# A change to a kernel

A Trainium2 kernel in raw Bass for eight cores. Each change is traced through the code before it is run; then its result is given, and at the end why.

## The inputs

From the reference program:

~~~python
kernel_name = 'mk_prb_d1_jaxref_1024_64761f'
def setup_inputs(seed: int = 0):
    np.random.seed(seed)
    _w = jnp.asarray
    def _L0_attn_setup():
        import jax, jax.numpy as jnp
        import numpy as np
        key = jax.random.key(seed)
        ks = jax.random.split(key, 5)
        B, T, D = (4, 4096, 1024)
        x = jax.random.normal(ks[0], (B, T, D), dtype=jnp.float32)
        Wqkv = jax.random.normal(ks[1], (D, 3 * D), dtype=jnp.float32) * D ** (-0.5)
        bqkv = jax.random.normal(ks[2], (3 * D,), dtype=jnp.float32) * 0.02
        Wout = jax.random.normal(ks[3], (D, D), dtype=jnp.float32) * D ** (-0.5)
        bout = jax.random.normal(ks[4], (D,), dtype=jnp.float32) * 0.02
        return {'x': x, 'Wqkv': Wqkv, 'bqkv': bqkv, 'Wout': Wout, 'bout': bout}
    _L0_attn_in = _L0_attn_setup()
    def _L0_ffn_setup():
        import jax, jax.numpy as jnp
        import numpy as np
        D_IN, D_HID = (1024, 4096)
        def _ternary(key, shape):
            return jax.random.randint(key, shape, -1, 2).astype(jnp.float32)
        def _tlin(x, w, s):
            return jnp.einsum('bsi,oi->bso', x, w) * s
        key = jax.random.key(seed)
        ks = jax.random.split(key, 12)
        inv = lambda fan: 1.0 / np.sqrt(fan).astype(np.float32)
        return {'x': jax.random.normal(ks[0], (4, 2048, D_IN), dtype=jnp.float32), 'w1_w': _ternary(ks[1], (D_HID, D_IN)), 'w1_s': jax.random.uniform(ks[2], (D_HID,), dtype=jnp.float32) * inv(D_IN), 'w2_w': _ternary(ks[3], (D_HID, D_IN)), 'w2_s': jax.random.uniform(ks[4], (D_HID,), dtype=jnp.float32) * inv(D_IN), 'h1_w': _ternary(ks[5], (D_HID, D_HID)), 'h1_s': jax.random.uniform(ks[6], (D_HID,), dtype=jnp.float32) * inv(D_HID), 'h2_w': _ternary(ks[7], (D_HID, D_HID)), 'h2_s': jax.random.uniform(ks[8], (D_HID,), dtype=jnp.float32) * inv(D_HID), 'w3_w': _ternary(ks[9], (D_IN, D_HID)), 'w3_s': jax.random.uniform(ks[10], (D_IN,), dtype=jnp.float32) * inv(D_HID)}
    _L0_ffn_in = _L0_ffn_setup()
    _d = {
        "L0_attn_x": _L0_attn_in["x"],
        "L0_attn_Wqkv": _L0_attn_in["Wqkv"],
        "L0_attn_bqkv": _L0_attn_in["bqkv"],
        "L0_attn_Wout": _L0_attn_in["Wout"],
        "L0_attn_bout": _L0_attn_in["bout"],
        "L0_ffn_w1_w": _L0_ffn_in["w1_w"],
        "L0_ffn_w1_s": _L0_ffn_in["w1_s"],
        "L0_ffn_w2_w": _L0_ffn_in["w2_w"],
        "L0_ffn_w2_s": _L0_ffn_in["w2_s"],
        "L0_ffn_h1_w": _L0_ffn_in["h1_w"],
        "L0_ffn_h1_s": _L0_ffn_in["h1_s"],
        "L0_ffn_h2_w": _L0_ffn_in["h2_w"],
        "L0_ffn_h2_s": _L0_ffn_in["h2_s"],
        "L0_ffn_w3_w": _L0_ffn_in["w3_w"],
        "L0_ffn_w3_s": _L0_ffn_in["w3_s"],
    }
    _x0 = _d["L0_attn_x"]
    _d["L0_attn_x"] = jax.random.normal(jax.random.fold_in(jax.random.key(seed), 1), (4, 4096, 1024), dtype=_x0.dtype)
    del _x0
    return _d
~~~

## The kernel

This version passes the check below. Parts that the changes do not touch are left out, as marked.

~~~python
import numpy as np
import ml_dtypes
import concourse.bass as bass
import concourse.mybir as mybir
from concourse.bass_utils import run_bass_kernel_spmd
from contextlib import ExitStack
F32 = mybir.dt.float32
BF16 = mybir.dt.bfloat16
F16 = mybir.dt.float16
AF = mybir.ActivationFunctionType
ALU = mybir.AluOpType
B, T, D, H = 4, 4096, 1024, 4096
NCORES = 8
TT = 1024
DC = D // 128
HC = H // 128
EPS = 1e-5
f32 = np.float32
NCH = 32
ROWLEN = 1028
# ... lines 21 to 27 stand in the diff
LAYER_GROUPS = [16, 16, 4]
LAYER_BASE = [0, 16, 32]
NG = 36
OPERAND = [
    {1: 0, 2: 2, 3: 5, 4: 6, 5: 1, 6: 3, 7: 4},
    {1: 7, 2: 9, 3: 10, 4: 3, 5: 8, 6: 0, 7: 1},
    {1: 2, 2: 4, 3: 6, 4: 0, 5: 5, 6: 7, 7: 8},
]
RESULT = [{11: 7, 12: 8, 21: 9, 22: 10}, {11: 2, 12: 5, 21: 4, 22: 6}]
NR = 9
WO_TILES = {u: [] for u in range(16)}
for n, u in enumerate([1, 2, 3, 4, 5, 5, 6, 7, 8, 8, 9, 10, 11, 11, 12, 13]):
    WO_TILES[u].append(n)
class Ring:
    def __init__(self):
        self.items = []
        self.at = {}
    def add(self, key):
        self.at[key] = len(self.items)
        self.items.append(key)
def ring_order():
    ring = Ring()
    for u in range(4):
        ring.add(("q", 0, u))
    for u in (3, 2, 1, 0):
        ring.add(("v", 0, u))
    ring.add(("bias", 0, 0))
    for t in range(2):
        for u in range(16):
            ring.add(("w1", t, u))
            ring.add(("w2", t, u))
            ring.add(("sw", t, u))
        for g in range(NG):
            for part in ("S1", "A11", "A21", "A22", "A12"):
                ring.add((part, t, g))
    return ring
def row_width(i):
    return (DC - i) * 128 + 1
def indent(i):
    return INDENT if row_width(i) % 512 == 1 else 0
def row_parts(i):
    ends = [e for e in range(512 - indent(i), row_width(i), 512)] + [row_width(i)]
    return list(zip([0] + ends, ends))
def psum_order():
    place, before, last = {}, {}, {}
    def use(key, *banks):
        place[key] = banks
        before[key] = []
        for b in banks:
            if last.get(b) is not None and last[b] not in before[key]:
                before[key].append(last[b])
# ... lines 79 to 95 stand in the diff
        use(("row", 0, i), *banks)
    use(("kv", 0, 0), 2, 3)
    n = 0
    for m, j in enumerate(KV_ORDER):
        for kind in ("Y", "Z") if j else ("Y",):
            use((kind, 0, j), *pair((0, 2, 3)[n % 3]))
            n += 1
    use(("chain", 0, 0), 0, 1)
    use(("chain", 0, 1), 2, 3)
    use(("second", 0, 0), 4, 5)
    use(("fifth", 0, 0), 6, 7)
    return place, before
def build_program():
    nc = bass.Bass("TRN2", target_bir_lowering=False, dynamic_dma_scratch_size=4096)
    x_hbm = nc.dram_tensor("x_fm", [D, T // 2], F32, kind="ExternalInput").ap()
    xt_hbm = nc.dram_tensor("x_tm", [T, D], F32, kind="ExternalInput").ap()
    bias_h = nc.dram_tensor("bias_kv", [128, 2048], F32, kind="ExternalInput").ap()
    wqkv = nc.dram_tensor("wqkv_t", [12, 128, 2048], F32, kind="ExternalInput").ap()
    wkt = nc.dram_tensor("wkt", [4, 128, 2052], F32, kind="ExternalInput").ap()
    wout = nc.dram_tensor("wout_t", [4, 128, 2048], F32, kind="ExternalInput").ap()
    w1 = nc.dram_tensor("w1_t", [16, 128, 2048], F32, kind="ExternalInput").ap()
    w2 = nc.dram_tensor("w2_t", [16, 128, 2048], F32, kind="ExternalInput").ap()
    h1 = nc.dram_tensor("h1_t", [64, 128, 2048], F32, kind="ExternalInput").ap()
    h2 = nc.dram_tensor("h2_t", [64, 128, 2048], F32, kind="ExternalInput").ap()
    w3 = nc.dram_tensor("w3_t", [16, 128, 2048], F32, kind="ExternalInput").ap()
    consts = nc.dram_tensor("consts", [128, 168], F32, kind="ExternalInput").ap()
    ones_h = nc.dram_tensor("ones_eye", [128, 384], F16, kind="ExternalInput").ap()
    out_h = nc.dram_tensor("out_fm", [D, T // 2], F32, kind="ExternalOutput").ap()
    part_h = nc.dram_tensor("part_fm", [D, T // 2], F32).ap()
    xn1_h = nc.dram_tensor("xn1", [128, DC * TT], F16).ap()
    RING = ring_order()
    PLACE, BEFORE = psum_order()
    with ExitStack() as ctx:
# ... lines 129 to 137 left out
        ps = en(nc.psum_tensor("ps", [128, 4096], F32))
        BK, BV, BO, S1C, S2C, H1C, H2C, S3C = 8, 16, 24, 32, 64, 96, 128, 160
        def block(b, lo=0, n=8192):
            return blk[:, b * 8192 + lo:b * 8192 + lo + n]
        def chunk(b, c, n=1):
            return block(b, c * 512, n * 512)
        def f32_at(b, lo, n):
            return block(b, lo // 2, 2 * n).bitcast(F32)
        def at(lo, n):
            return blk[:, lo:lo + n]
# ... lines 148 to 151 left out
        xs = [at(lo, 2048).bitcast(F32) for lo in (33024, 35072, 37120, 39168, 51456, 53504, 65552, 67600)]
        xT = [at(lo, 1024) for lo in (45856, 46880, 47904, 48928, 69648, 70672)]
# ... lines 154 to 161 left out
        mv, rstd, nmr, nsq, root = (small[:, lo:lo + n] for lo, n in ((0, 64), (64, 32), (96, 32), (128, 32), (160, 32)))
        bn = [small[:, 192 + 12 * j:204 + 12 * j] for j in range(2)]
        rsum, bias_sq = small[:, 216:217], small[:, 217:218]
        rsum_h = at(57088, 2)[:, 0:1]
        mrow = {}
        lo = 41216
        for i in range(DC):
            mrow[i] = at(lo, row_width(i))
            lo += row_width(i) + 1
        pbuf = [[at(lo + n * 1024, 1024) for n in range(2)] for lo in (45856, 47904, 52480)]
        qbuf = [block(7), block(8)]
        xn_buf = [block(9), block(10)]
        xo = [f32_at(10, j * 4096, TT) for j in range(4)]
        wo_sb = [block(3, u * 2048, 2048) for u in range(4)]
        temps = {"a": (ta[:, :], tb[:, :], tu[:, :]),
                 "b": tuple(at(51456 + j * 1024, 1024).bitcast(F32) for j in range(3))}
        x_sums = [block(4), block(10)]
        pt = [f32_at(1, j * 2048, 512) for j in range(8)]
        ot = [f32_at(3, j * 2048, 512) for j in range(8)]
        def sil(t, q):
            lo = 6144 + (11, 12, 21, 22).index(q) * 512
            return x_sums[t][:, lo:lo + 512]
        def x_part(c, h):
            return xn_buf[0].rearrange("p (c t) -> p c t", c=DC)[:, c:c + 4, h * 512:(h + 1) * 512]
        def x_sum(t, n):
            return x_sums[t][:, (n - 2) * 2048:(n - 1) * 2048].rearrange("p (c t) -> p c t", c=4)
        def rows(buf, c, n=TT):
            return buf[:, c * n:(c + 1) * n]
        def slot(pos, n=2048):
            return ring[:, (pos % NR) * 2048:(pos % NR) * 2048 + n]
# ... lines 192 to 203 stand in the diff
        s_x = [sem(f"s_x{j}") for j in range(NXS)]
# ... lines 205 to 211 stand in the diff
        s_xo = [sem(f"s_xo{j}") for j in range(4)]
        s_po = [sem(f"s_po{j}") for j in range(4)]
        s_save = sem("s_save")
        s_load = sem("s_load")
        s_pt = [sem(f"s_pt{j}") for j in range(8)]
        s_ot = [sem(f"s_ot{j}") for j in range(8)]
        s_nrm, s_wo, s_row, s_Y, s_Z, s_kv = sem("s_nrm"), sem("s_wo"), sem("s_row"), sem("s_Y"), sem("s_Z"), sem("s_kv")
        s_mm = {kind: sem("s_mm_" + kind) for kind in ("k", "q")}
        s_W = {k: sem(f"s_W{k}") for k in range(1, 8)}
        s_first, s_u2, s_U3 = sem("s_first"), sem("s_u2"), sem("s_U3")
        s_d = {q: sem(f"s_d{q}") for q in (11, 12, 22)}
        s_sil = {q: sem(f"s_sil{q}") for q in (11, 12, 21, 22)}
        s_h = {q: sem(f"s_h{q}") for q in (11, 12, 21, 22)}
        s_ws, s_xT, s_wot = sem("s_ws"), sem("s_xT"), sem("s_wot")
        s_P = {k: sem(f"s_P{k}") for k in range(1, 8)}
        s_take, s_sqq, s_xt, s_mrow = sem("s_take"), sem("s_sqq"), sem("s_xt"), sem("s_mrow")
        s_vln, s_rstd, s_kln, s_root = sem("s_vln"), sem("s_rstd"), sem("s_kln"), sem("s_root")
        s_qln, s_rq = sem("s_qln"), sem("s_rq")
        s_a = sem("s_a")
        s_g = {q: sem(f"s_g{q}") for q in (11, 12, 21, 22)}
        s_bn, s_ag, s_nmr, s_xr, s_kp = (sem(n) for n in ("s_bn", "s_ag", "s_nmr", "s_xr", "s_kp"))
        s_rs, s_rsh, s_py, s_pz, s_p = sem("s_rs"), sem("s_rsh"), sem("s_py"), sem("s_pz"), sem("s_p")
        s_fold = sem("s_fold")
        s_diag, s_kvc = sem("s_diag"), sem("s_kvc")
        s_qs, s_qk, s_add = sem("s_qs"), sem("s_qk"), sem("s_add")
        s_S = {n: sem(f"s_S{n}") for n in range(1, 5)}
        s_T = {n: sem(f"s_T{n}") for n in range(1, 5)}
        s_b, s_u3, s_c22, s_c21, s_c12 = sem("s_b"), sem("s_u3"), sem("s_c22"), sem("s_c21"), sem("s_c12")
        s_y = {q: sem(f"s_y{q}") for q in (11, 12, 21, 22)}
        def own_tile(g):
            return xn_buf[g // 8 % 2].rearrange("p (c t) -> p c t", c=DC)[:, :, g % 8 * 128:(g % 8 + 1) * 128]
        def group_of(t, layer, j):
            return t * NG + LAYER_BASE[layer] + j
        def where(G):
            t, g = divmod(G, NG)
            layer = 0 if g < 16 else 1 if g < 32 else 2
            return t, layer, g - LAYER_BASE[layer]
        def result_count(G):
            t, layer, j = where(G)
            return t * 32 + LAYER_BASE[layer] + j + 1
        def y_count(G):
            t, layer, j = where(G)
            return t * 4 + j + 1
        def t_count(t, layer, q):
            return t * 12 + layer * 4 + q + 1
# ... lines 257 to 263 stand in the diff
                return s_kq, n + 1
            if kind == "q":
                return s_take, i * DC + n + 1
            if kind == "qn":
                return s_qln, i + 1
            if kind == "row":
                return s_mrow, ROWS.index(n) + 1
            if kind == "Y" and n == 0:
                return s_p, KV_ORDER.index(0) + 1
            if kind in ("Y", "Z"):
                return s_py if kind == "Y" else s_pz, [j for j in KV_ORDER if j].index(n) + 1
            return s_diag, 1
        def unit_count(t, u):
            return t * 16 + u + 1
        def pair_count(w, t, u):
            return 2 * (t * 16 + u) + 1 + "ab".index(w)
        def sum_count(t, u, n):
            return 4 * (t * 16 + u) + n
        def ring_done(pos):
            kind, i, n = RING.items[pos]
            if kind == "q":
                return s_mm["q"], 2 * DC
            if kind == "bias":
                return s_B, DC + 1
            if kind == "v":
                return s_p, {3: 3, 2: 7}.get(n, len(KV_ORDER))
            if kind in ("w1", "w2", "sw"):
                return s_W[3], pair_count("a" if kind == "w1" else "b", i, n)
            if kind == "A11":
# ... lines 293 to 296 left out
        for pos, (kind, _, _) in enumerate(RING.items):
# ... lines 298 to 300 left out
        def landed(eng, key):
            pos = RING.at[key]
            eng.wait_ge(s_w[pos % NR], fills[pos])
            return slot(pos)
        def weight_source(kind, i, n):
# ... lines 306 to 311 left out
            quarter = ("A11", "A21", "A22", "A12").index(kind)
            layer, j = where(n)[1:]
            return (h1, h2, w3)[layer][j * 4 + quarter, :, :]
        def pool_program(po):
# ... lines 316 to 318 left out
            def load(key):
                pos = RING.at[key]
                po.dma_start(out=slot(pos), in_=weight_source(*key)).then_inc(s_w[pos % NR], 16)
            for pos, (kind, i, n) in enumerate(RING.items):
# ... lines 323 to 346 left out
        Y_AT = {key: n for n, key in enumerate(Y)}
# ... lines 348 to 386 left out
            def load_part(n):
                t, j, q = Y[n]
                r, col = y_place(t, j, q)
                sp.dma_start(out=pt[n % 8], in_=part_h[r, col]).then_inc(s_pt[n % 8], 16)
            for t in range(2):
                sp.wait_ge(s_P[7], group_of(t, 1, 15) + 1)
                if t == 0:
                    sp.wait_ge(s_P[2], group_of(0, 1, 15) + 1)
                    sp.dma_start(out=xn_buf[0], in_=xn1_h).then_inc(s_load, 16)
                for n in range(16 * t, 16 * t + 8):
                    load_part(n)
                for n in range(16 * t, 16 * t + 16):
                    _, j, q = Y[n]
                    r, col = y_place(t, j, q)
                    sp.wait_ge(s_y[q], t * 4 + j + 1)
                    if n == len(Y) - 1:
                        sp.dma_start(out=out_h[r, col.start:col.start + 256], in_=ot[n % 8][:, 0:256]
                                     ).then_inc(s_ot[n % 8], 16)
                        sp.wait_ge(s_y[q], t * 4 + j + 2)
                        sp.dma_start(out=out_h[r, col.start + 256:col.stop], in_=ot[n % 8][:, 256:512]
                                     ).then_inc(s_ot[n % 8], 16)
                        continue
                    sp.dma_start(out=out_h[r, col], in_=ot[n % 8]).then_inc(s_ot[n % 8], 16)
                    if n + 8 < 16 * t + 16:
                        load_part(n + 8)
            for j in range(8):
                sp.wait_ge(s_ot[j], 80 if j == (len(Y) - 1) % 8 else 64)
        def pe_program(pe):
            def room(key):
# ... lines 416 to 446 stand in the diff
                out = area(("T", 0, g)).bitcast(F16)
                for c in range(DC):
                    m = pe.transpose(out[:, c * 128:(c + 1) * 128], xt[g][:, c * 128:(c + 1) * 128], eye)
                m.then_inc(s_tp, 1)
            def key_form(g):
                pe.wait_ge(s_ev, g + 1)
                room(("U", 0, g))
                out = area(("U", 0, g))
                for i in range(DC):
                    if g == 0:
                        pe.wait_ge(*taken(("G", 0, i)))
                    if g < 16:
                        left = rows(xn_buf[g // 8], i)[:, g % 8 * 128:(g % 8 + 1) * 128]
                    else:
                        left = xT[g % NXT][:, i * 128:(i + 1) * 128]
                    for b in range(3):
                        lo, hi = max(i * 128, b * 512 - INDENT), min((b + 1) * 512 - INDENT, D + 1)
                        if lo < hi:
                            m = pe.matmul(out[:, INDENT + lo:INDENT + hi], left,
                                          mrow[i][:, lo - i * 128:hi - i * 128],
                                          start=(i == 0), stop=(i == (1, 5, DC - 1)[b]),
                                          skip_group_check=True)
                m.then_inc(s_mm["k"], 1)
            def query(s, oc):
                if s == 0 and oc == 0:
                    for u in range(4):
                        landed(pe, ("q", 0, u))
                room(("q", s, oc))
                for kc in range(DC):
                    w = slot(RING.at[("q", 0, kc // 2)])
                    lo = kc % 2 * 1024 + oc * 128
                    for h, out in enumerate(halves(("q", s, oc))):
                        m = pe.matmul(out, w[:, lo:lo + 128], rows(xn_buf[s], kc)[:, h * 512:(h + 1) * 512],
                                      start=(kc == 0), stop=(kc == DC - 1))
                m.then_inc(s_mm["q"], 1)
            def norm_pair(s, j):
# ... lines 483 to 486 left out
                for h, out in enumerate(halves(("qn", s, 0))):
                    m = pe.matmul(out, ones_b, sq[:, h * 512:(h + 1) * 512], start=(j == 0), stop=(j == 3))
                m.then_inc(s_nrm, 1)
            def gram_row(i):
                room(("row", 0, i))
                out = area(("row", 0, i))
                for g in range(NCH):
                    if i == ROWS[0]:
                        pe.wait_ge(s_xr, g + 1)
                    for lo, hi in row_parts(i):
                        m = pe.matmul(out[:, indent(i) + lo:indent(i) + hi], xt[g][:, i * 128:(i + 1) * 128],
                                      xt[g][:, i * 128 + lo:i * 128 + hi], start=(g == 0), stop=(g == NCH - 1))
                m.then_inc(s_row, 1)
            def bias_part():
                room(("kv", 0, 0))
                for i in range(DC + 1):
                    pe.wait_ge(s_B, i + 1)
                    if i < DC:
                        pe.wait_ge(s_mrow, ROWS.index(i) + 1)
# ... lines 506 to 509 left out
                    for h, out in enumerate(halves(("kv", 0, 0))):
# ... lines 511 to 513 left out
            def sums_of_column(j):
                for kind in ("Y", "Z") if j else ("Y",):
                    room((kind, 0, j))
                    parts = list(range(j + (kind == "Y")))
                    for i in parts:
                        pe.wait_ge(s_mrow, ROWS.index(i) + 1)
                        left = mrow[i][:, (j - i) * 128:(j - i + 1) * 128]
                        for h, out in enumerate(halves((kind, 0, j))):
                            if kind == "Y":
                                right = slot(RING.at[("v", 0, i // 2)])[:, i % 2 * 1024 + h * 512:i % 2 * 1024 + (h + 1) * 512]
# ... lines 524 to 528 left out
            def add_up(m):
                pe.wait_ge(s_p, m + 1)
                part = pbuf[m % 3][0]
                for h, out in enumerate(halves(("kv", 0, 0))):
# ... lines 533 to 535 left out
            def unit_product(w, k, t, u):
                n = "ab".index(w)
                xn = xn_buf[0]
                wt = slot(RING.at[("w1" if w == "a" else "w2", t, u)])
                sw = slot(RING.at[("sw", t, u)])
                out = ps[:, {2: 4, 5: 6, 3: 6}.get(k, 2 * (u % 2)) * 512 + n * 512:][:, 0:512]
                for c in range(4):
# ... lines 543 to 547 left out
                    right = {1: rows(xn, c)[:, 0:512], 2: rows(xn, 4 + c)[:, 0:512], 3: rows(xn, 4 + c)[:, 512:1024],
                             5: rows(xn, c)[:, 512:1024]}.get(k)
                    if right is None:
                        right = x_sums[t][:, {6: 0, 7: 1, 4: 2}[k] * 2048 + c * 512:][:, 0:512]
                    m = pe.matmul(out, left, right, start=(k in (1, 2, 5) and c == 0), stop=(c == 3),
                                  skip_group_check=k not in (1, 2, 5))
# ... lines 554 to 636 left out
            def attention_out(n, u):
                s, oc = divmod(n, DC)
                pe.wait_ge(s_wot, 64)
                w = wo_sb[oc // 2]
# ... lines 641 to 644 left out
                for kc in range(DC):
                    if oc == 0:
                        pe.wait_ge(s_qk, s * DC + kc + 1)
                    for h in range(2):
                        m = pe.matmul(ps[:, (4 + h) * 512:(5 + h) * 512],
                                      w[:, kc * 256 + oc % 2 * 128:kc * 256 + (oc % 2 + 1) * 128],
# ... lines 651 to 653 left out
            def product(k, G, w, first, part=range(16)):
                t, layer, j = where(G)
                for kc in part:
# ... lines 657 to 664 left out
                    m = pe.matmul(bank(k, G), w[:, kc * 128:(kc + 1) * 128], chunk(OPERAND[layer][k], kc),
                                  start=(first and kc == 0), stop=(kc == 15),
                                  skip_group_check=not first)
                if kc == 15:
                    m.then_inc(s_P[k], 1)
            def finish(G):
                t, _, g = G // NG, 0, G % NG
                pe.wait_ge(s_u3, G + 1)
                product(4, G, slot(RING.at[("A22", t, g)]), False)
                pe.wait_ge(s_c22, G + 1)
                pe.wait_ge(s_S[4], G + 1)
                if G == 2 * NG - 1:
                    w = slot(RING.at[("A12", t, g)])
                    for out, lo in zip(last_banks, (0, 256)):
                        for kc in range(16):
                            m = pe.matmul(out, w[:, kc * 128:(kc + 1) * 128],
                                          chunk(OPERAND[2][3], kc)[:, lo:lo + 256], start=(kc == 0), stop=(kc == 15))
                        m.then_inc(s_P[3], 1)
                    return
                product(3, G, slot(RING.at[("A12", t, g)]), False)
# ... lines 685 to 708 left out
                if j == 0:
                    second(G, range(0, 8))
                    if g == 0:
                        pe.wait_ge(s_sil[21], unit_count(t, 15))
                        pe.wait_ge(s_h[21], unit_count(t, 15))
                    fifth(G)
                    sixth(G, w)
                    second(G, range(8, 16))
                else:
                    fifth(G)
                    sixth(G, w)
                    second(G)
                seventh(G)
            def second(G, part=range(16)):
                t, g = divmod(G, NG)
                pe.wait_ge(s_a, G + 1)
                product(2, G, landed(pe, ("A12", t, g)), False, part)
            def fifth(G):
                t, g = divmod(G, NG)
                pe.wait_ge(s_S[1], G + 1)
                if g > 1:
                    pe.wait_ge(s_c12, G - 1)
                product(5, G, slot(RING.at[("S1", t, g)]), True)
            def sixth(G, w):
                pe.wait_ge(s_S[2], G + 1)
                if G % NG > 0:
                    pe.wait_ge(s_c21, G)
                product(6, G, w, True)
            def seventh(G):
                t, g = divmod(G, NG)
# ... lines 739 to 744 stand in the diff
                    transpose_chunk(g + 2)
                key_form(g)
            for s in range(2):
                for oc in range(DC):
                    query(s, oc)
                    if oc in (3, 5, 7):
                        norm_pair(s, oc // 2 - 1)
                    if (s, oc) == (1, 0):
                        norm_pair(0, 3)
            for n, i in enumerate(ROWS):
                gram_row(i)
                if n == 0:
                    norm_pair(1, 3)
            for v in range(4):
                landed(pe, ("v", 0, v))
            bias_part()
            for m, j in enumerate(KV_ORDER):
                sums_of_column(j)
                if m > 1:
                    add_up(m - 2)
            add_up(len(KV_ORDER) - 2)
            for t in range(2):
                hidden1(t)
                for g in range(NG):
                    group(t * NG + g)
                finish(t * NG + NG - 1)
        def act_program(ac):
            def inverse_deviation(m):
                r = rstd[:, 2 * m:2 * m + 2]
                ac.wait_ge(s_ag, 2 * m + 2)
                ac.activation(r, mv[:, 4 * m + 1:4 * m + 4:2], AF.Ln, bias=f32(EPS)).then_inc(s_vln, 1)
                ac.wait_ge(s_vln, m + 1)
                ac.activation(r, r, AF.Exp, scale=f32(-0.5)).then_inc(s_rstd, 1)
            def normalise(g):
                ac.wait_ge(s_nmr, g // 2 + 1)
                ac.activation(xt[g][:, 0:D], xs[g % NXS], AF.Identity, bias=nmr[:, g:g + 1],
# ... lines 781 to 787 stand in the diff
            def take_chunk(g):
                ac.wait_ge(s_tp, g + 1)
                src = area(("T", 0, g)).bitcast(F16).rearrange("p (c t) -> p c t", c=DC)
                if g < 16:
                    dst = own_tile(g)
                else:
                    dst = xT[g % NXT].rearrange("p (c t) -> p c t", c=DC)
                    if g >= 16 + NXT:
                        ac.wait_ge(s_mm["k"], g - NXT + 1)
                ac.activation(dst, src, AF.Identity).then_inc(s_ev, 1)
            def key_roots():
                ac.wait_ge(s_kq, NCH)
                ac.wait_ge(s_bb, 1)
                ac.activation(root, nsq, AF.Ln, bias=bias_sq).then_inc(s_kln, 1)
                ac.wait_ge(s_kln, 1)
                ac.activation(root, root, AF.Exp, scale=f32(-0.25)).then_inc(s_root, 1)
            def query_norm(s):
                ac.wait_ge(s_nrm, s * 4 + 4)
                if s:
                    ac.wait_ge(s_qs, s * DC)
                ac.activation(rq_b, area(("qn", s, 0)), AF.Ln).then_inc(s_qln, 1)
                ac.wait_ge(s_qln, s + 1)
                ac.activation(rq_b, rq_b, AF.Exp, scale=f32(-0.5)).then_inc(s_rq, 1)
            def take_q(s, oc):
                n = s * DC + oc
                J = n // 2
                dst = rows(qbuf[s], oc)
                ac.wait_ge(s_mm["q"], n + 1)
                ac.activation(dst, area(("q", s, oc)), AF.Identity, bias=cst[:, oc:oc + 1]).then_inc(s_take, 1)
                if oc % 2:
# ... lines 818 to 822 left out
                ac.activation(kp_odd if oc % 2 else kp[J % 3], dst, AF.Square).then_inc(s_sqq, 1)
            def take_row(i):
                ac.wait_ge(s_row, ROWS.index(i) + 1)
                ac.activation(mrow[i], area(("row", 0, i))[:, indent(i):indent(i) + row_width(i)], AF.Identity,
                              scale=MSCALE).then_inc(s_mrow, 1)
            def chain(w, t, u):
                n = 2 * (u % 2) + "ab".index(w)
                return ps[:, n * 512:(n + 1) * 512]
# ... lines 831 to 845 left out
            def silu(q, t, u):
                src = {11: temps["a"][0], 12: temps["a"][1], 22: temps["a"][2]}.get(q)
                if q == 21:
                    ac.wait_ge(s_W[4], pair_count("a", t, u))
                    src = chain("a", t, u)
# ... lines 851 to 857 left out
                ac.activation(sil(t, q), src, AF.Silu, scale=cst[:, col:col + 1]).then_inc(s_sil[q], 1)
# ... lines 859 to 880 left out
            def results(G, q, src, after):
                t, layer, j = where(G)
                if layer == 2:
                    return
                n = j if q in (11, 12) else j + 16
                col = (H1C, H2C)[layer] + n
                ac.wait_ge(*after)
                if G == 0 and q == 22:
                    for r in range(4):
                        ac.wait_ge(s_po[r], 64)
                ac.activation(chunk(RESULT[layer][q], j), src, AF.Gelu,
                              scale=cst[:, col:col + 1]).then_inc(s_g[q], 1)
            def rest(G):
                results(G, 22, tu[:, :], (s_c22, G + 1))
                results(G, 21, ta[:, :], (s_c21, G + 1))
            def group(G):
                t, layer, j = where(G)
                g = G % NG
                if g > 0:
                    rest(G - 1)
                if g > 0:
                    ac.wait_ge(s_P[1], G + 1)
                    if where(G - 1)[1] < 2:
                        ac.wait_ge(s_g[21], result_count(G - 1))
                    else:
                        ac.wait_ge(s_y[21], y_count(G - 1))
                    ac.activation(ta[:, :], bank(1, G), AF.Identity).then_inc(s_a, 1)
                    results(G - 1, 12, tb[:, :], (s_c12, G))
                results(G, 11, bank(1, G), (s_P[2], G + 1))
# ... lines 910 to 916 stand in the diff
            normalise(2)
            take_chunk(1)
            for g in range(NCH):
                if g + 3 < NCH:
                    normalise(g + 3)
                if g % 2 == 0 and g // 2 + 2 < NCH // 2:
                    inverse_deviation(g // 2 + 2)
                if g + 2 < NCH:
                    take_chunk(g + 2)
            key_roots()
            ac.wait_ge(s_ini, 16)
            for s in range(2):
                for oc in range(DC):
                    take_q(s, oc)
                    if (s, oc) == (1, 1):
                        query_norm(0)
            for n, i in enumerate(ROWS):
                take_row(i)
                if n == 0:
                    query_norm(1)
            for t in range(2):
                gate(t)
                for g in range(NG):
                    group(t * NG + g)
        def dve_program(ve):
            def measure(g):
                ve.wait_ge(s_x[g % NXS], 16 * (g // NXS + 1))
                if g >= 2:
                    ve.wait_ge(s_ag, g - 1)
                for h in range(2):
                    ve.bn_stats(bn[g % 2][:, 6 * h:6 * h + 6], xs[g % NXS][:, h * 512:(h + 1) * 512]).then_inc(s_bn, 1)
            def aggregate(g):
                ve.wait_ge(s_bn, 2 * g + 2)
                ve.bn_aggr(mv[:, 2 * g:2 * g + 2], bn[g % 2]).then_inc(s_ag, 1)
            def shift(m):
                ve.wait_ge(s_rstd, m + 1)
                ve.scalar_tensor_tensor(nmr[:, 2 * m:2 * m + 2], mv[:, 4 * m:4 * m + 4:2], -1.0, rstd[:, 2 * m:2 * m + 2],
# ... lines 954 to 960 stand in the diff
            def square_sum(g):
                ve.wait_ge(s_mm["k"], g + 1)
                if g == 0:
                    ve.wait_ge(s_fill, 1)
                if g:
                    ve.wait_ge(s_kq, g)
                ve.scalar_tensor_tensor(unread, area(("U", 0, g))[:, INDENT:INDENT + D + 1], 1.0, xt[g][:, 0:D + 1],
                                        ALU.mult, ALU.mult, accum_out=nsq[:, g:g + 1]).then_inc(s_kq, 1)
            def bias_square():
                ve.wait_ge(s_kq, NCH)
                b = landed(ve, ("bias", 0, 0))[:, 0:1024]
                ve.scalar_tensor_tensor(unread[:, 0:1024], b, 1.0, b, ALU.mult, ALU.mult,
                                        accum_out=bias_sq).then_inc(s_bb, 1)
            def scale_chunk(g):
                ve.wait_ge(s_root, 1)
                ve.tensor_scalar(xt[g], xt[g], root[:, g:g + 1], None, ALU.mult).then_inc(s_xr, 1)
            def norm_pair(s, j):
                J = s * 4 + j
                ve.wait_ge(s_sqq, 2 * J + 2)
                ve.tensor_tensor(kp[J % 3], kp[J % 3], kp_odd, ALU.add).then_inc(s_kp, 1)
            def scale_by_norm(s, oc):
                ve.wait_ge(s_rq, s + 1)
                ve.tensor_mul(rows(qbuf[s], oc), rows(qbuf[s], oc), rq_b).then_inc(s_qs, 1)
            def sum_of_roots():
                ve.wait_ge(s_root, 1)
                ve.scalar_tensor_tensor(nsq, root, MSCALE, root, ALU.mult, ALU.mult, accum_out=rsum).then_inc(s_rs, 1)
                ve.wait_ge(s_rs, 1)
                ve.tensor_copy(rsum_h, rsum).then_inc(s_rsh, 1)
            def mix_weights(i):
# ... lines 990 to 1002 left out
                ve.tensor_tensor(mixed[i], slot(RING.at[("v", 0, i // 2)])[:, i % 2 * 1024:(i % 2 + 1) * 1024], bk,
# ... lines 1004 to 1007 left out
            def column_products(m):
# ... lines 1009 to 1011 left out
                left, right = wk[j], slot(RING.at[("v", 0, j // 2)])[:, j % 2 * 1024:(j % 2 + 1) * 1024]
                y, z = area(("Y", 0, j)), area(("Z", 0, j)) if j else None
# ... lines 1014 to 1021 left out
                n = [i for i in KV_ORDER if i].index(j)
# ... lines 1023 to 1028 left out
            def extract_kv():
                ve.wait_ge(s_kv, len(KV_ORDER))
                ve.wait_ge(s_qs, 2 * DC)
                ve.scalar_tensor_tensor(rq_b.rearrange("p (c t) -> p c t", c=DC),
                                        area(("kv", 0, 0)).rearrange("p (c t) -> p c t", c=DC), 1.0 / MSCALE,
# ... lines 1034 to 1038 left out
            def scale_by_kv(s, oc):
                ve.wait_ge(s_kvc, 1)
                ve.tensor_scalar(rows(qbuf[s], oc), rows(qbuf[s], oc), kv_acc[:, oc:oc + 1], None,
# ... lines 1042 to 1061 left out
            def weight_sum(t, u, n):
                return slot(RING.at[("sw", t, u)])[:, (n - 1) * 1024:n * 1024].rearrange("p (k c o) -> p k c o", k=2, c=4)
# ... lines 1064 to 1089 left out
            def add_temp(w, q, t, u):
                j, k, bank_of = {11: (0, 2, 4), 12: (1, 3, 6), 22: (2, 5, 6)}[q]
                n = bank_of + "ab".index(w)
# ... lines 1093 to 1096 left out
                ve.tensor_tensor(tmp, ps[:, n * 512:(n + 1) * 512], tmp, ALU.add).then_inc(s_d[q], 1)
            def gate_quarter(q, t, u):
                if q == 21:
                    n = 2 * (u % 2) + 1
                    src = ps[:, n * 512:(n + 1) * 512]
                    ve.wait_ge(s_W[4], pair_count("b", t, u))
                else:
                    src = temps["b"][(11, 12, 22).index(q)]
# ... lines 1105 to 1108 left out
                ve.scalar_tensor_tensor(chunk(dst, u), src, cst[:, col:col + 1], sil(t, q),
# ... lines 1110 to 1113 left out
            def gate(t):
                for u in range(17):
# ... lines 1116 to 1135 left out
                    if u < 16:
                        add_temp("a", 11, t, u)
                        add_temp("b", 11, t, u)
                        if t == 0 and u == 0:
                            input_sum(0, 4)
                            extract_kv()
                            for oc in range(DC):
                                scale_by_kv(0, oc)
# ... lines 1144 to 1149 left out
                    if t == 0 and u == 1:
                        for oc in range(DC):
                            scale_by_kv(1, oc)
# ... lines 1153 to 1157 left out
            def second_sum(G):
                t, g = divmod(G, NG)
                s1, a11 = slot(RING.at[("S1", t, g)]), slot(RING.at[("A11", t, g)])
# ... lines 1161 to 1163 left out
            def attention_out(n):
# ... lines 1165 to 1167 left out
                ve.scalar_tensor_tensor(xo[n % 4], ps[:, 2048:3072], cst[:, BO + c:BO + c + 1],
# ... lines 1169 to 1216 left out
            def last_output(G):
# ... lines 1218 to 1222 left out
                for i, (src, half) in enumerate(zip(last_banks, (slice(0, 256), slice(256, 512)))):
                    ve.wait_ge(s_P[3], G + 1 + i)
                    ve.scalar_tensor_tensor(ot[n % 8][:, half], src, scale, tb[:, half],
                                            ALU.mult, ALU.add).then_inc(s_y[12], 1)
            def early_sums(G):
# ... lines 1228 to 1232 left out
                s1 = slot(at["S1"])
# ... lines 1234 to 1237 left out
            def group(G):
# ... lines 1239 to 1245 left out
                a11 = slot(RING.at[("A11", t, g)])
# ... lines 1247 to 1266 left out
                ve.tensor_tensor(tb[:, :], bank(6, G), ta[:, :], ALU.add).then_inc(s_b, 1)
                if j == 0:
                    if layer == 0:
                        t_sum(3, t, layer, 3)
                    if layer > 0:
                        ve.wait_ge(s_P[6], G)
                        ve.wait_ge(s_g[21], result_count(G - 1))
                    for q in range(2):
                        t_sum(4, t, layer, q)
                a12 = landed(ve, ("A12", t, g))
                ve.wait_ge(s_P[2], G + 1)
                ve.wait_ge(s_S[2], G + 1)
                ve.tensor_tensor(a12, a12, a11, ALU.subtract).then_inc(s_S[4], 1)
                output(G, 11, bank(1, G), (s_P[2], G + 1))
                if j == 0:
                    for q in range(2, 4):
                        t_sum(4, t, layer, q)
                if layer < 2 and j % 4 == 0 and j > 0:
                    ve.wait_ge(s_g[11], result_count(G - 1))
                    ve.wait_ge(s_g[12], result_count(G - 1))
                    t_sum(1, t, layer + 1, j // 4 - 1)
                if t == 0 and g in (NG - 3, NG - 2):
                    ve.wait_ge(s_load, 16)
                    ve.wait_ge(s_P[3], group_of(0, 1, 15) + 1)
                    for n in (1, 2) if g == NG - 3 else (3, 4):
                        input_sum(1, n)
                if g == NG - 1:
                    rest_22(G)
                    if t == 1:
# ... lines 1296 to 1305 stand in the diff
            aggregate(2)
            aggregate(3)
            take_form(3)
            shift(1)
# ... lines 1310 to 1317 stand in the diff
                if g + 6 < NCH:
                    measure(g + 6)
                if g % 2 == 0 and g // 2 + 2 < NCH // 2:
                    shift(g // 2 + 2)
                square_sum(g)
                if g + 6 < NCH:
                    aggregate(g + 6)
            bias_square()
            for j in range(8):
                for g in range(4 * j, 4 * j + 4):
                    scale_chunk(g)
                norm_pair(*divmod(j, 4))
                if j >= 6:
                    for oc in range(4 * j - 24, 4 * j - 20):
                        scale_by_norm(0, oc)
            sum_of_roots()
            for oc in range(DC):
                scale_by_norm(1, oc)
            for i in range(DC + 1):
                mix_weights(i)
            input_sum(0, 1)
            unit_sums(0, 0)
            for m in range(len(KV_ORDER)):
                column_products(m)
            ve.wait_ge(s_ini, 16)
            input_sum(0, 2)
            input_sum(0, 3)
            for t in range(2):
                gate(t)
# ... lines 1347 to 1405 left out
    for core in range(NCORES):
# ... lines 1407 to 1411 left out
    for core in range(NCORES):
# ... lines 1413 to 1416 left out
~~~

## The check

Each version is built for the chip and then run in the instruction-level simulator with its race detector on. The run must end, and the outputs must be finite and agree with the reference within bounds. A version can fail by a data race, a semaphore race, a deadlock, NaN or inf, wrong values, a read of memory that it has not written, or a refusal by the build. The simulator fills memory that was never written with NaN and refuses most reads of bytes that still belong to an earlier tile.

## Change 1, to the kernel above

~~~diff
--- before.py
+++ after.py
@@ -21,7 +21,10 @@
 NXS = 8
 NXT = 6
 MSCALE = 0.0625
-FORMS = [0, 1, 2, 5, 3, 4, 6, 7]
+FORMS = [1, 0, 6, 7, 2, 5, 3, 4]
+FORMS_ACT, FORMS_DVE = [1, 0, 2], [6, 7, 5, 3, 4]
+FORM_AT = {6: 1, 7: 258, 4: 256}
+WARM = 36
 ROWS = [1, 0, 2, 3, 4, 5, 6, 7]
 INDENT = 256
 KV_ORDER = [6, 0, 7, 1, 5, 2, 4, 3]
@@ -79,17 +82,17 @@
             last[b] = key
     def pair(n):
         return 2 * n, 2 * n + 1
-    for i, banks in zip(FORMS, ((0, 1, 2), (3, 4), (5, 6), (7,), (0, 1), (3, 4), (2,), (5,))):
+    for i, banks in zip(FORMS, ((3, 4), (0, 1, 2), (2,), (2,), (5, 6), (7,), (3, 4), (0, 1))):
         use(("G", 0, i), *banks)
     for g in range(2):
         use(("T", 0, g), 7 - g % 2)
     for g in range(NCH):
         if g + 2 < NCH:
             use(("T", 0, g + 2), 7 - g % 2)
-        use(("U", 0, g), *range(3 * (g % 2), 3 * (g % 2) + 3))
+        use(("U", 0, g), *range(3 - 3 * (g % 2), 6 - 3 * (g % 2)))
     for s in range(2):
         for oc in range(DC):
-            use(("q", s, oc), *pair(oc % 3))
+            use(("q", s, oc), *pair(oc % 3 if s else (2, 0, 1, 2, 0, 1, 2, 1)[oc]))
             if (s, oc) in ((0, 3), (1, 3)):
                 use(("qn", s, 0), 6, 7)
     for i, banks in zip(ROWS, ((0, 1), (2, 3, 4), (6, 7), (0, 1), (2, 3), (5,), (4,), (6,))):
@@ -192,12 +195,15 @@
         def area(key):
             banks = PLACE[key]
             return ps[:, banks[0] * 512:(banks[-1] + 1) * 512]
+        def form_area(i):
+            return area(("G", 0, i))[:, FORM_AT.get(i, 0):]
         def halves(key):
             return [ps[:, b * 512:(b + 1) * 512] for b in PLACE[key]]
         def bank(k, G):
             n = {1: 0, 2: 0, 6: 1, 7: 1, 4: 1}.get(k, 2 + G % 2)
             return ps[:, n * 512:(n + 1) * 512]
         last_banks = [ps[:, b * 512:b * 512 + 256] for b in (4, 5)]
+        idle = slot(8, 512)
         def sem(name):
             return en(nc.semaphore(name))
         s_ini, s_one = sem("s_ini"), sem("s_one")
@@ -205,7 +211,7 @@
         s_kt = [sem(f"s_kt{u}") for u in range(4)]
         s_wk = sem("s_wk")
         s_tp, s_G, s_ev, s_U, s_kq, s_bb = sem("s_tp"), sem("s_G"), sem("s_ev"), sem("s_U"), sem("s_kq"), sem("s_bb")
-        s_form = sem("s_form")
+        s_form, s_idle = sem("s_form"), sem("s_idle")
         s_Bk, s_Bv, s_B, s_kb = sem("s_Bk"), sem("s_Bv"), sem("s_B"), sem("s_kb")
         s_fill = sem("s_fill")
         s_w = [sem(f"s_w{j}") for j in range(NR)]
@@ -257,7 +263,7 @@
         def taken(key):
             kind, i, n = key
             if kind == "G":
-                return (s_U, n + 1) if n < 3 else (s_form, FORMS.index(n) - 2)
+                return (s_U, FORMS_ACT.index(n) + 1) if n in FORMS_ACT else (s_form, FORMS_DVE.index(n) + 1)
             if kind == "T":
                 return s_ev, n + 1
             if kind == "U":
@@ -416,31 +422,31 @@
                 for old in BEFORE[key]:
                     pe.wait_ge(*taken(old))
             def gram_step(i, e):
-                out, width = area(("G", 0, i)), row_width(i)
+                out, width, at_col = form_area(i), row_width(i), FORM_AT.get(i, 0)
                 w = kt[e // 2][:, e % 2 * 1026:e % 2 * 1026 + 1025]
-                for lo in range(0, width, 512):
-                    hi = min(lo + 512, width)
+                ends = [end for end in range(512 - at_col, width, 512)] + [width]
+                for lo, hi in zip([0] + ends, ends):
                     m = pe.matmul(out[:, lo:hi], w[:, i * 128:(i + 1) * 128], w[:, i * 128 + lo:i * 128 + hi],
-                                  start=(e == 0), stop=(e == DC - 1))
-                if e == DC - 1:
-                    m.then_inc(s_G, 1)
+                                  start=(e == 0 and i not in (6, 7)), stop=(e == DC - 1),
+                                  skip_group_check=(i in (0, 6, 7)))
+                if e == DC - 1 and i not in (0, 6):
+                    m.then_inc(s_G, 3 if i == 7 else 1)
             def weights_gram():
                 for u in range(4):
                     pe.wait_ge(s_kt[u], 16)
                     if u < 3:
                         for e in (2 * u, 2 * u + 1):
-                            for i in FORMS[0:4]:
+                            for i in FORMS[0:6]:
                                 gram_step(i, e)
-                for i in FORMS[0:4]:
+                for i in FORMS[0:6]:
                     gram_step(i, 6)
                     gram_step(i, 7)
                 pe.wait_ge(s_one, 16)
-                for n, i in enumerate(FORMS[4:8]):
+                for n, i in enumerate(FORMS[6:8]):
                     room(("G", 0, i))
                     for e in range(DC):
                         gram_step(i, e)
-                    if n < 2:
-                        transpose_chunk(n)
+                    transpose_chunk(n)
             def transpose_chunk(g):
                 pe.wait_ge(s_xt, g + 1)
                 room(("T", 0, g))
@@ -739,6 +745,9 @@
                 pe.wait_ge(s_b, G + 1)
                 pe.wait_ge(s_S[3], G + 1)
                 product(7, G, landed(pe, ("A21", t, g)), False)
+            pe.wait_ge(s_idle, 1)
+            for n in range(WARM):
+                pe.matmul(ps[:, 3584:4096], idle[:, 0:128], idle, start=True, stop=True)
             weights_gram()
             for g in range(NCH):
                 if g + 2 < NCH:
@@ -781,7 +790,7 @@
                               scale=rstd[:, g:g + 1]).then_inc(s_xt, 1)
             def take_form(i):
                 ac.wait_ge(s_G, FORMS.index(i) + 1)
-                src = area(("G", 0, i))
+                src = form_area(i)
                 ac.activation(mrow[i][:, 0:128], src[:, 0:128], AF.Identity)
                 ac.activation(mrow[i][:, 128:row_width(i)], src[:, 128:row_width(i)], AF.Identity,
                               scale=f32(2.0)).then_inc(s_U, 1)
@@ -910,7 +919,7 @@
             inverse_deviation(0)
             normalise(0)
             normalise(1)
-            for i in range(3):
+            for i in FORMS_ACT:
                 take_form(i)
             take_chunk(0)
             inverse_deviation(1)
@@ -954,7 +963,7 @@
                                         ALU.mult, ALU.mult).then_inc(s_nmr, 1)
             def take_form(i):
                 ve.wait_ge(s_G, FORMS.index(i) + 1)
-                src = area(("G", 0, i))
+                src = form_area(i)
                 ve.tensor_copy(mrow[i][:, 0:128], src[:, 0:128])
                 ve.tensor_scalar(mrow[i][:, 128:row_width(i)], src[:, 128:row_width(i)], 2.0, None,
                                  ALU.mult).then_inc(s_form, 1)
@@ -1296,10 +1305,13 @@
                         fold_12(G)
                     rest_21_12(G)
             bias = slot(RING.at[("bias", 0, 0)])
+            ve.memset(idle, 0.0).then_inc(s_idle, 1)
             for g in range(2):
                 measure(g)
                 aggregate(g)
             shift(0)
+            take_form(6)
+            take_form(7)
             take_form(5)
             measure(2)
             measure(3)
@@ -1310,8 +1322,6 @@
             measure(4)
             aggregate(4)
             take_form(4)
-            take_form(6)
-            take_form(7)
             measure(5)
             aggregate(5)
             for g in range(NCH):
~~~

### Trace

1. The diff, hunk by hunk.
 - Constants: FORMS becomes [1,0,6,7,2,5,3,4], with FORMS_ACT [1,0,2], FORMS_DVE [6,7,5,3,4], FORM_AT and WARM = 36.
 - psum_order: form banks become 1:(3,4), 0:(0,1,2), 6:(2), 7:(2), 2:(5,6), 5:(7), 3:(3,4), 4:(0,1). The U parity is swapped, and the q pairs for s=0 are 2,0,1,2,0,1,2,1.
 - form_area is new, and `idle = slot(8, 512)`. Semaphore s_idle is new.
 - taken("G"): counts come from the two lists.
 - gram_step: column offsets, changed start flags, and s_G increments of 0, 1 or 3. weights_gram: six forms in the first phase, two in the second.
 - PE: 36 warm matmuls into ps columns 3584:4096, which is bank 7.
 - ACT: takes 1, 0, 2. DVE: memset of idle, takes 6 and 7 before 5, and drops the late takes of 6 and 7.

2. Widths and bank fit. row_width gives 1025, 897, 769, 641, 513, 385, 257, 129 for rows 0 to 7. Form 0 fills banks 0 and 1 and column 0 of bank 2. Form 6 takes columns 1 to 257 of bank 2, and form 7 takes 258 to 386. They are disjoint and below 512. Form 4 starts at column 256 of bank 0: ends = [256, 513], so 256 columns fall in bank 0 and 257 in bank 1. Form 3 splits 512+129, form 2 512+257, form 1 512+385. No matmul crosses a bank.

3. Do forms 6 and 7 accumulate onto stale bits, having start=False at e=0? The order at e=0 is 1, 0, 6, 7, 2, 5. Form 0's third part, `out[:,1024:1025]`, carries start=True. The Trainium skill's PSUM page says first_mm clears the bits of the whole 2 KiB bank over the quadrants written, and M=128 covers all four. Forms 6 and 7 then overwrite at e=0 and add from e=1. Form 0 at e=1 has start=False, so nothing is cleared again. The sums are right.

4. s_G by hand. At the end of phase one: form 1 gives 1, forms 0 and 6 give none, form 7 gives +3 to reach 4, form 2 reaches 5, form 5 reaches 6. Then 3 reaches 7 and 4 reaches 8. Takes wait for FORMS.index+1: 1→1, 0→2, 6→3, 7→4, 2→5, 5→6, 3→7, 4→8. Waits for 2, 3 and 4 all open at the jump to 4, so no reader enters bank 2 while PE writes it. An engine increment of 3 is unusual beside the overview's "by 1"; no printed builder line refuses it.

5. taken counts. ACT increments s_U in order 1, 0, 2, giving 1, 2, 3, which matches FORMS_ACT. DVE increments s_form in order 6, 7, 5, 3, 4, which matches FORMS_DVE. room for form 3 waits for form 1 (s_U≥1), form 4 for form 0 (s_U≥2), T0 on bank 7 for form 5 (s_form≥3), T1 on bank 6 for form 2 (s_U≥3). U0 on banks 3 to 5 waits for 3 and 2. U1 on banks 0 to 2 waits for 4 and 7; form 6 precedes 7 on DVE, and form 0 was awaited before form 4.

6. Deadlock? PE: form 3, transpose 0 (s_xt≥1, s_form≥3), form 4, transpose 1. DVE reaches take 5 after shift(0), which needs only s_rstd≥1. take_form(3) needs s_G 7, before transpose 0. shift(1) needs inverse_deviation(1), after ACT's take_chunk(0), which needs transpose 0, already free. take_form(4) needs s_G 8, whose room is s_U≥2. transpose 2 needs normalise(2), hence shift(1). The chain moves.

7. Query banks. (0,0) uses 4,5 last held by U30; (0,1) uses 0,1 of U31; (0,2) uses 2,3 of both; (0,7) uses 2,3 of (0,5). For s=1, (1,0) follows (0,4) and (1,1) follows (0,7). BEFORE is computed from the same use calls, so the waits follow.

8. mrow written earlier. mrow[6] spans 45452 to 45708 and mrow[7] 45710 to 45838, below xT at 45856 and above the xs buffers ending at 41216. The kt placement is left out.

9. Warm matmuls. `pe.wait_ge(s_idle, 1)` follows the memset, so the operands are written zeros. Bank 7 is next written by form 5 with start=True on the same engine. The products are never read.

10. Who else writes slot 8? Ring positions are q 0–3, v 4–7, bias 8, so slot(8) is the bias slot and its DMA comes from po. Its waits are left out. Is it ordered behind the memset and warm reads? Printed lines do not decide this; it is a possible race only.

11. Bank 2 readers. ACT's take_form(0) reads `src[:, 128:row_width(i)]`, whose last column 1024 is bank 2, column 0. DVE's take_form(6) and take_form(7) read bank 2 columns 1 to 386. What orders the two? ACT waits s_G≥2, DVE waits s_G≥3 and ≥4; all are met by the same increment to 4. Neither waits on s_U or s_form of the other. The PSUM page says any two engines on one bank × quadrant collide, reads against reads included, even at disjoint columns, and colliding reads may return wrong data. All quadrants are used by both.

12. Timing of that pair. By the errata formula DVE spends about four short operations, roughly 1 µs, on forms 6 and 7. ACT first reads 128 columns, about 250 ns, then 897 columns with bank 2 last, so its touch falls near 1.1 µs after the jump. If form 1's take is still running on ACT the touch is later. Overlap is possible rather than certain, but no semaphore excludes it. Before the change the first-phase readers held separate banks.

13. Weighing. Arithmetic, bits, counts and progress all close. Left open are the unordered ACT and DVE reads of bank 2, visible in printed lines, and the bias DMA into slot 8, whose waits are unseen. Both would be met as unordered access. Whether the detector counts two reads of one bank is the doubt that leaves a pass quite likely. The forecast is a PSUM bank conflict on bank 2.

Verdict before the run: it fails with a data race (chance of passing: 47 in 100).

### Result

The version failed with a data race.

~~~text
PsumBankConflict: PSUM bank conflict (core 0): Activation READ(ps) and the earlier DVE READ(ps) both use PSUM bank 2, partitions 0-31, and nothing orders them: the earlier instruction is DVE instruction #9 and engine Activation is only synchronized with DVE instructions through #8.
Prior Instruction I-14851 : DVE TensorCopy out=[dt.float16@blk_set+45452:[[90112, 128], [1, 128]]] in=[dt.float32@ps_set+1025:[[4096, 128], [1, 128]]] 
Current Instruction I-19186 : ACT Activation out=[dt.float16@blk_set+41344:[[90112, 128], [1, 897]]] in=[dt.float32@ps_set+128:[[4096, 128], [1, 897]], 0, 2, 0] func=ActivationFunctionType.Identity  update:S[s_U]++1
~~~

## Trying a fix

Step 11 found it: the current instruction is ACT's 897-column read from ps+128 in take_form(0), and DVE instruction #9 is take_form(6)'s copy from ps+1025. ACT, synchronized with DVE through #8, must wait for s_form at 2, past forms 6 and 7, before that read.

~~~diff
--- before.py
+++ after.py
@@ -793,4 +793,6 @@
                 src = form_area(i)
                 ac.activation(mrow[i][:, 0:128], src[:, 0:128], AF.Identity)
+                if i == 0:
+                    ac.wait_ge(s_form, 2)
                 ac.activation(mrow[i][:, 128:row_width(i)], src[:, 128:row_width(i)], AF.Identity,
                               scale=f32(2.0)).then_inc(s_U, 1)
~~~

DVE raises s_form to 1 after form 6 and to 2 after form 7, so both finish with bank 2 before ACT enters it. DVE needs only s_rstd at 1 and s_G at 4, neither behind ACT's form 0 take, so no cycle appears. The unseen waits around slot 8 and kt could still hide a second fault; a pass is likelier. Chance of passing: 84 in 100.

The patched version passed the check.

The run confirms that the wait closes the bank 2 race and deadlocks nothing; the patched version was not run on a chip. It cures the fault, giving up the overlap of form 0's second read with both DVE takes, though only its last column is in bank 2. "DVE needs only s_rstd at 1 and s_G at 4" omits DVE's earlier waits on `s_x` and `s_bn` in `measure` and `aggregate`; neither is behind ACT's form 0 take. "ACT must wait": a DVE wait on `s_U` would order them too. Slot 8 rests on left-out waits.

## Why change 1 failed

Before the change form 6 also used bank 2, but in the second phase: `room(("G", 0, 6))` held PE's form 6 until form 0 was taken, so no DVE read of it could meet ACT's.

The deciding rule, in the message and the Trainium skill's PSUM page, covers two engines on one bank and quadrant, reads included. On a chip an overlap in time raises `PSUM_COLLISION` and can corrupt the reads; not run.

The trace in hindsight. Step 11 decided it, and it holds. Recounted: step 8's 45452 is the message's output address, and step 12's four DVE operations come to about 0.9 µs by the cited formula.

The result settles step 13's doubt: the detector does report two reads of one bank. The pass also shows that the build accepts step 4's increment of 3, which the patched version keeps.

Step 10 rested on left-out waits. The patched version keeps the same memset of slot 8, and no race was reported there; what orders it is not printed. Step 8 left the `kt` placement open.

To carry over. When PSUM regions are packed into one bank and one semaphore jump releases them, list every engine that reads or writes that bank in the same quadrant. Keep those accesses on one engine (TensorE matmuls from different row tiles excepted) or order those of different engines by a semaphore, because disjoint columns do not prevent a collision.
